# A change to a kernel

A Trainium2 kernel in Tile for eight cores. Each change is traced through the code before it is run; then its result is given, and at the end why.

## The inputs

From the reference program:

~~~python
kernel_name = 'mk_flamingo_gated_d1_seqx_r8_8b3bd0'
~~~

The reference program's inputs, by name, type and shape, before any split over the cores:

~~~text
x: bfloat16 [2, 256, 256]
ctx_512: bfloat16 [2, 512, 64]
g_xattn: bfloat16 [1]
g_ffn: bfloat16 [1]
L0_xattn_Wq: bfloat16 [256, 256]
L0_xattn_Wkv_expand: bfloat16 [512, 64]
L0_xattn_Wout: bfloat16 [256, 256]
L0_ffn_router_weight: bfloat16 [64, 256]
L0_ffn_gate_up_proj: bfloat16 [64, 256, 192]
L0_ffn_down_proj: bfloat16 [64, 96, 256]
~~~

## The kernel

This version passes the check below.

~~~python
import numpy as np
import ml_dtypes
from concourse import mybir
import concourse.bass as bass
BF = mybir.dt.bfloat16
F32 = mybir.dt.float32
F16 = mybir.dt.float16
F32R = mybir.dt.float32r
ACT = mybir.ActivationFunctionType
ALU = mybir.AluOpType
AX = mybir.AxisListType
GROUPS = [list(range(8))]
NEG = -1.0e30
def input_shard_spec():
    core = ("core_a", "core_b", "hbm")
    return {
        "x": ("core_a", ("core_b", "hbm"), None),
        "ctx_512": ("core_a", None, None),
        "L0_ffn_gate_up_proj": (core, None, None),
        "L0_ffn_down_proj": (core, None, None),
    }
SELM, THR, HM, T1 = 0, 128, 144, 148
SEL, ESEL, TRI, LOW, PERM, T2 = 0, 32, 160, 224, 288, 544
def _tables():
    p = np.arange(128)
    row = np.arange(64)
    tok = 4 * (row % 16) + row // 16
    a = np.zeros((128, T1), ml_dtypes.bfloat16)
    a[:, SELM : SELM + 128] = (p[None, :] % 32) == (p[:, None] % 32)
    thr = np.zeros((128, 2, 4), np.float32)
    for half in range(2):
        for b in range(4):
            thr[:, half, b] = 64 * b + tok[32 * half + p % 32]
    a[:, THR:HM] = thr.reshape(128, 8).view(ml_dtypes.bfloat16)
    a[:, HM:T1] = 0.25 * (((p[:, None] // 16) % 4) == np.arange(4)[None, :])
    b = np.zeros((128, T2), ml_dtypes.bfloat16)
    b[:, SEL : SEL + 32] = (p[:, None] % 32) == np.arange(32)[None, :]
    b[:, ESEL : ESEL + 128] = p[:, None] == (p // 16)[None, :]
    b[0:64, TRI : TRI + 64] = tok[:, None] <= tok[None, :]
    b[64, TRI : TRI + 64] = -128.0
    b[65, TRI : TRI + 64] = -0.5
    core = np.arange(8)
    b[:, LOW : LOW + 64] = -1.0 * (core[None, :] < core[:, None]).reshape(1, 64)
    for half in range(2):
        b[0:64, PERM + 128 * half : PERM + 128 * half + 32] = row[:, None] == tok[None, 32 * half : 32 * half + 32]
    c = np.zeros((128, 400), ml_dtypes.bfloat16)
    c[0:4, 0:128] = (p[None, :] // 32) == np.arange(4)[:, None]
    huge = np.zeros((4, 4, 68), np.float32)
    huge[:, :, 64:68] = 2.0**126 * (1 - np.eye(4))[:, None, :]
    c[0:4, 128:400] = huge.reshape(4, 272)
    return a, b, c
def kernel(tc, ins, outs):
    nc = tc.nc
    out = outs[0]
    x, ctx = ins["x"], ins["ctx_512"]
    wq, wkv, wo = ins["L0_xattn_Wq"], ins["L0_xattn_Wkv_expand"], ins["L0_xattn_Wout"]
    wr, wgu, wd = ins["L0_ffn_router_weight"], ins["L0_ffn_gate_up_proj"], ins["L0_ffn_down_proj"]
    t1, t2, t3 = _tables()
    tab1_d = nc.inline_tensor(t1, name="tab1")
    tab3_d = nc.inline_tensor(t3, name="tab3")
    tab2_d = nc.inline_tensor(t2, name="tab2")
    with (
        tc.sbuf_pool(name="sb", bufs=1) as sb,
        tc.psum_pool(name="ps", bufs=1) as ps,
        tc.manual_schedule(),
    ):
        def S(shape, dt, name):
            return sb.tile(shape, dt, name=name)
        def P(name, shape, dt, bank):
            return ps.tile(shape, dt, name=name, tag=f"bank{bank}", bufs=1)
        xh = [S([128, 8, 2, 32], BF, f"xh{h}") for h in range(2)]
        tots = S([64, 8, 1], F32, "tots")
        wv = S([8, 8, 64], BF, "wv")
        yr = S([128, 4, 9, 32], BF, "yr")
        fin = [S([128, 8, 32], BF, f"fin{t}") for t in range(4)]
        shared = [a[:] for a in xh] + [tots[:], wv[:], yr[:]] + [a[:] for a in fin]
        with tc.collective(replica_groups=GROUPS, shared_outs=shared, sems=14) as cc:
            def send(i, dst, src, **pattern):
                inc = cc.remote_dma_broadcast_einops(dst, src, remote_sem=cc.sems[i], **pattern)
                cc.wait_inc(cc.sems[i], inc, acquire=[dst])
            wm = S([128, 512], BF, "wm")
            nc.vector.memset(wm[:], 0.0)
            def warm(dst, n=1, start=False):
                for _ in range(n):
                    nc.tensor.matmul(dst, wm[:, 0:128], wm[:, 0 : dst.shape[-1]], start=start, stop=True, skip_group_check=True)
            x_s = S([64, 256], BF, "x_s")
            nc.sync.dma_start(out=x_s[:], in_=x[0, :, :])
            wq_s = S([128, 2, 256], BF, "wq_s")
            nc.scalar.dma_start(out=wq_s[:], in_=wq[:, :].rearrange("(t p) i -> p t i", p=128))
            tab1 = S([128, T1], BF, "tab1_s")
            nc.scalar.dma_start(out=tab1[:], in_=tab1_d[:, :])
            wkv_s = S([128, 4, 64], BF, "wkv_s")
            nc.sync.dma_start(out=wkv_s[:], in_=wkv[:, :].rearrange("(t p) i -> p t i", p=128))
            ctx_s = S([128, 2, 64], BF, "ctx_s")
            nc.sync.dma_start(out=ctx_s[:], in_=ctx[0, 0:256, :].rearrange("(t p) l -> p t l", p=128))
            gx_s = S([128, 2], BF, "gx_s")
            nc.sync.dma_start(out=gx_s[:, 0:1], in_=ins["g_xattn"][:].partition_broadcast(128))
            nc.sync.dma_start(out=gx_s[:, 1:2], in_=ins["g_ffn"][:].partition_broadcast(128))
            wo_s = S([128, 2, 256], BF, "wo_s")
            nc.sync.dma_start(out=wo_s[:], in_=wo[:, :].rearrange("(t p) i -> p t i", p=128))
            tab2 = S([128, T2], BF, "tab2_s")
            nc.sync.dma_start(out=tab2[:], in_=tab2_d[:, :])
            tab3 = S([128, 400], BF, "tab3_s")
            nc.sync.dma_start(out=tab3[:], in_=tab3_d[:, :])
            wr_s = S([64, 256], BF, "wr_s")
            nc.sync.dma_start(out=wr_s[:], in_=wr[:, :])
            wgu_s = S([128, 2, 2, 768], BF, "wgu_s")
            for k in range(2):
                for gu in range(2):
                    nc.sync.dma_start(
                        out=wgu_s[:, k, gu].rearrange("p (e i) -> p e i", e=8),
                        in_=wgu[:, k * 128 : (k + 1) * 128, gu * 96 : gu * 96 + 96].rearrange("e p i -> p e i"),
                    )
            wd_s = S([128, 6, 256], BF, "wd_s")
            nc.sync.dma_start(out=wd_s[:], in_=wd[:, :, :].rearrange("e i h -> (e i) h").rearrange("(p t) h -> p t h", p=128))
            ident = S([128, 128], BF, "ident")
            one = S([128, 128], BF, "one")
            nc.gpsimd.memset(one[:], 1.0)
            nc.gpsimd.affine_select(
                ident[:], one[:], [[-1, 128]], ALU.is_equal, 0.0, base=0, channel_multiplier=1
            )
            ident32 = S([32, 32], F32, "ident32")
            mhalf = S([64, 1], F32, "mhalf")
            nc.gpsimd.memset(mhalf[:], -0.5)
            st1 = S([64, 9], F32, "st1")
            st2 = [S([32, 9], F32, f"st2{X}") for X in range(2)]
            for st in [st1] + st2:
                nc.gpsimd.memset(st[:, 6:8], 0.0)
                nc.gpsimd.memset(st[:, 8:9], 256e-5)
            kio = S([128, 256], BF, "kio")
            nc.gpsimd.iota(kio[:], [[1, 256]], base=0, channel_multiplier=0, allow_small_or_imprecise_dtypes=True)
            va = S([128, 2, 4, 68], BF, "va")
            nc.gpsimd.memset(va[:, :, :, 64:68], 1.0)
            pid = nc.gpsimd.partition_id()
            nc.vector.bn_stats(st1[:, 0:6], x_s[:])
            mv1 = S([64, 2], F32, "mv1")
            nc.vector.bn_aggr(mv1[:], st1[:])
            rstd1 = S([64, 1], F32, "rstd1")
            nc.gpsimd.tensor_tensor(rstd1[:], mv1[:, 1:2], mhalf[:], ALU.pow)
            thr = S([128, 2], F32, "thr")
            nc.gpsimd.tensor_copy(
                thr[:], tab1[:, THR:HM].bitcast(F32).rearrange("p (h b) -> p h b", h=2)[:, :, bass.ds(pid % 4, 1)].rearrange("p h b -> p (h b)")
            )
            nc.gpsimd.tensor_scalar(ident32[:], ident[0:32, 0:32], -1.0, None, ALU.mult)
            m01 = S([128, 128], BF, "m01")
            nc.gpsimd.memset(m01[:], 0.0)
            nc.gpsimd.memset(m01[64:66, 0:64], 1.0)
            wt = S([128, 128], BF, "wt")
            nc.gpsimd.memset(wt[:], 0.0)
            om = [S([128, 4, 4, 16], BF, f"om{t}") for t in range(2)]
            hTr = S([128, 2, 128], F16, "hTr")
            nx = [S([128, 256], F32, f"nx{X}") for X in range(2)]
            dg = [S([128, 32], F32, f"dg{X}") for X in range(2)]
            oT = [S([128, 2, 128], BF, f"oT{X}") for X in range(2)]
            for X in range(2):
                nc.gpsimd.memset(oT[X][:], 0.0)
                nc.gpsimd.memset(dg[X][:], 0.0)
                nc.gpsimd.memset(nx[X][:], 0.0)
            nc.gpsimd.memset(hTr[:, :, 64:128], 0.0)
            low = S([64, 8], BF, "low")
            nc.gpsimd.tensor_copy(low[:], tab2[0:64, LOW : LOW + 64].rearrange("p (c r) -> p c r", c=8)[:, bass.ds(pid, 1), :].rearrange("p c r -> p (c r)"))
            mask = S([128, 2, 256], BF, "mask")
            def make_mask(half):
                nc.vector.tensor_scalar(mask[:, half, :], kio[:], thr[:, half : half + 1], NEG, ALU.is_gt, ALU.mult)
            fill = P("wm_p", [128, 512], F32, 3)[:]
            warm(fill, 6, True)
            wqT_p = [P(f"wqT_p{k}", [128, 256], BF, (5, 2)[k]) for k in range(2)]
            wkT_p = P("wkT_p", [64, 256], BF, 6)
            wvT_p = P("wvT_p", [64, 256], BF, 7)
            ctxT_p = P("ctxT_p", [64, 256], BF, 4)
            for k in range(2):
                for t in range(2):
                    nc.tensor.transpose(
                        wqT_p[k][:, t * 128 : (t + 1) * 128], wq_s[:, t, k * 128 : (k + 1) * 128], ident[:]
                    )
            for t in range(2):
                nc.tensor.transpose(wkT_p[:, t * 128 : (t + 1) * 128], wkv_s[:, t, :], ident[:])
            for t in range(2):
                nc.tensor.transpose(ctxT_p[:, t * 128 : (t + 1) * 128], ctx_s[:, t, :], ident[:])
            wkT = S([64, 256], BF, "wkT")
            wvT = S([64, 256], BF, "wvT")
            ctxT = S([64, 256], BF, "ctxT")
            wqT = [S([128, 256], BF, f"wqT{k}") for k in range(2)]
            xn = S([64, 256], BF, "xn")
            xnT = S([128, 2, 64], BF, "xnT")
            kT = [S([128, 256], BF, f"kT{t}") for t in range(2)]
            qb = [S([128, 2, 4, 32], BF, f"qb{X}") for X in range(2)]
            nc.scalar.copy(wqT[0][:], wqT_p[0][:])
            nc.vector.tensor_scalar(xn[:], x_s[:], mv1[:, 0:1], rstd1[:], ALU.subtract, ALU.mult)
            nc.scalar.copy(wkT[:], wkT_p[:])
            nc.vector.tensor_copy(wqT[1][:], wqT_p[1][:])
            xnT_p = P("xnT_p", [128, 2, 64], BF, 5)
            for k in range(2):
                nc.tensor.transpose(xnT_p[:, k, :], xn[:, k * 128 : (k + 1) * 128], ident[0:64, 0:64])
            for t in range(2):
                nc.tensor.transpose(wvT_p[:, t * 128 : (t + 1) * 128], wkv_s[:, 2 + t, :], ident[:])
            nc.scalar.copy(ctxT[:], ctxT_p[:])
            make_mask(0)
            nc.vector.tensor_copy(
                xnT[:].rearrange("p k (t j) -> p k t j", t=4), xnT_p[:].rearrange("p k (j t) -> p k t j", t=4)
            )
            make_mask(1)
            nc.scalar.copy(wvT[:], wvT_p[:])
            s_p = {}
            def add_mask(n):
                s_p[n] = P(f"s_p{n}", [128, 256], F32, n)
                rows = slice(64 * (n % 2), 64 * (n % 2) + 32)
                nc.tensor.matmul(
                    s_p[n][:], tab1[rows, SELM : SELM + 128], mask[rows, n // 4, :], start=True, stop=False, skip_group_check=True
                )
            def scores(X, i):
                rows = slice(64 * (i % 2), 64 * (i % 2) + 64)
                nc.tensor.matmul(
                    s_p[4 * X + i][:],
                    qb[X][rows, i // 2].rearrange("p a q -> p (a q)"),
                    kT[i // 2][rows, :],
                    start=False,
                    stop=True,
                    skip_group_check=True,
                )
            kT_p = [P(f"kT_p{t}", [128, 256], F32, (6, 4)[t]) for t in range(2)]
            qT_p = P("qT_p", [128, 2, 64], F32, 5)
            def keys(t):
                nc.tensor.matmul(kT_p[t][:], wkT[:, t * 128 : (t + 1) * 128], ctxT[:], start=True, stop=True)
            add_mask(0)
            add_mask(1)
            keys(0)
            for t in range(2):
                for k in range(2):
                    nc.tensor.matmul(
                        qT_p[:, t, :], wqT[k][:, t * 128 : (t + 1) * 128], xnT[:, k, :], start=(k == 0), stop=(k == 1)
                    )
            keys(1)
            v_p = P("v_p", [128, 2, 256], F32, 7)
            for kt in range(2):
                nc.tensor.matmul(v_p[:, kt, :], ctxT[:, kt * 128 : (kt + 1) * 128], wvT[:], start=True, stop=True)
            nc.scalar.copy(kT[0][:], kT_p[0][:])
            nc.scalar.copy(kT[1][:], kT_p[1][:])
            for X, t, n in ((0, 0, 1), (0, 1, 1), (1, 0, 2)):
                nc.vector.tensor_tensor(
                    qb[X][:, t : t + n],
                    qT_p[:, t : t + n, 32 * X : 32 * X + 32].unsqueeze(2).broadcast_to([128, n, 4, 32]),
                    tab1[:, HM : HM + 4].unsqueeze(1).unsqueeze(3).broadcast_to([128, n, 4, 32]),
                    ALU.mult,
                )
            tg = S([128, 2], F32, "tg")
            nc.scalar.activation(tg[:], gx_s[:], ACT.Tanh)
            nc.scalar.activation(
                va[:, :, :, 0:64], v_p[:].rearrange("p t (a c) -> p t a c", a=4), ACT.Copy, scale=tg[:, 0:1]
            )
            scores(0, 0)
            scores(0, 1)
            add_mask(2)
            add_mask(3)
            scores(0, 2)
            scores(0, 3)
            woT = S([128, 2, 256], BF, "woT")
            add_mask(4)
            add_mask(5)
            add_mask(6)
            add_mask(7)
            for i in range(4):
                scores(1, i)
            warm(s_p[7][:], 2)
            nm = [S([128, 1], F32, f"nm{n}") for n in range(8)]
            p_s = [S([128, 256], BF, f"p_s{n}") for n in range(8)]
            pT = [S([128, 2, 2, 128], BF, f"pT{n}") for n in range(4)]
            rc = [S([128, 4, 4], F32, f"rc{X}") for X in range(2)]
            y_p, o_p, pT_ps, oT_ps = {}, {}, {}, {}
            def neg_max(X, i):
                n = 4 * X + i
                nc.vector.tensor_reduce(nm[n][:], s_p[n][:], AX.X, ALU.max, negate=True)
            def exps(X, i):
                n = 4 * X + i
                nc.scalar.activation(p_s[n][:], s_p[n][:], ACT.Exp, bias=nm[n][:])
            def trans(X, m, bank):
                pT_ps[X, m] = P(f"pT_p{X}{m}", [128, 2, 2, 128], BF, bank)
                for a in range(2):
                    for kt in range(2):
                        nc.tensor.transpose(
                            pT_ps[X, m][:, a, kt, :], p_s[4 * X + 2 * m + a][:, kt * 128 : (kt + 1) * 128], ident[:]
                        )
            def trans_one(n, bank):
                p = P(f"pT_q{n}", [128, 2, 128], BF, bank)
                for kt in range(2):
                    nc.tensor.transpose(p[:, kt, :], p_s[n][:, kt * 128 : (kt + 1) * 128], ident[:])
                nc.vector.tensor_copy(pT[n // 2][:, n % 2], p[:])
            def values(X, i):
                for kt in range(2):
                    nc.tensor.matmul(
                        o_p[X][:, i, :],
                        pT[2 * X + i // 2][:, i % 2, kt, :],
                        va[:, kt, i, :],
                        start=False,
                        stop=(kt == 1),
                        skip_group_check=True,
                    )
            def clear(X, bank):
                o_p[X] = P(f"o_p{X}", [128, 4, 68], F32, bank)
                nc.tensor.matmul(
                    o_p[X][:].rearrange("p i c -> p (i c)"), tab3[:, 0:128], tab3[:, 128:400], start=True, stop=False, skip_group_check=True
                )
            def denominators(X):
                nc.vector.reciprocal(rc[X][:], o_p[X][:, :, 64:68])
            def scale_o(X):
                nc.vector.tensor_tensor(
                    om[X][:],
                    o_p[X][:, :, 0:64].rearrange("p i (a c) -> p i a c", a=4),
                    rc[X][:].unsqueeze(3).broadcast_to([128, 4, 4, 16]),
                    ALU.mult,
                )
            def project(X, bank):
                oT_ps[X] = P(f"oT_p{X}", [128, 2, 32], F32, bank)
                for t in range(2):
                    nc.tensor.matmul(
                        oT_ps[X][:, t, :],
                        om[X][:, 2 * t : 2 * t + 2].rearrange("p i a c -> p (i a c)"),
                        tab2[:, SEL : SEL + 32],
                        start=True,
                        stop=True,
                    )
            def residual(X, bank):
                y_p[X] = P(f"y_p{X}", [128, 512], F32, bank)
                nc.tensor.matmul(
                    y_p[X][:, 0:256], tab2[0:64, PERM + 128 * X : PERM + 128 * X + 128], x_s[:], start=True, stop=False
                )
            def output(X):
                for t in range(2):
                    nc.tensor.matmul(y_p[X][:, 0:256], oT[X][:, t, :], woT[:, t, :], start=False, stop=(t == 1))
            for i in range(4):
                neg_max(0, i)
                exps(0, i)
            neg_max(1, 0)
            trans(0, 0, 0)
            neg_max(1, 1)
            nc.scalar.copy(pT[0][:], pT_ps[0, 0][:])
            warm(s_p[7][:], 1)
            trans_one(2, 1)
            trans_one(3, 2)
            exps(1, 0)
            exps(1, 1)
            neg_max(1, 2)
            exps(1, 2)
            neg_max(1, 3)
            exps(1, 3)
            fill = P("fill1", [128, 512], F32, 1)[:]
            warm(fill, 1, True)
            clear(0, 3)
            for i in range(4):
                values(0, i)
            denominators(0)
            scale_o(0)
            woT_p = P("woT_p", [128, 2, 256], BF, 0)
            for t in range(2):
                for o in range(2):
                    nc.tensor.transpose(
                        woT_p[:, t, o * 128 : (o + 1) * 128], wo_s[:, o, t * 128 : (t + 1) * 128], ident[:]
                    )
            nc.scalar.copy(woT[:], woT_p[:])
            scrap = S([64, 1], F32, "scrap")
            nc.scalar.activation(scrap[:], mhalf[:], ACT.Silu)
            trans(1, 0, 4)
            residual(0, 2)
            nc.vector.tensor_copy(pT[2][:], pT_ps[1, 0][:])
            project(0, 1)
            nc.vector.tensor_copy(oT[0][:, :, 0:32], oT_ps[0][:])
            trans(1, 1, 6)
            nc.vector.tensor_copy(pT[3][:], pT_ps[1, 1][:])
            clear(1, 5)
            values(1, 0)
            values(1, 1)
            output(0)
            values(1, 2)
            values(1, 3)
            residual(1, 0)
            dummy = P("dummy", [128, 512], F32, 7)[:]
            warm(dummy, 2, True)
            mv2 = [S([32, 2], F32, f"mv2{X}") for X in range(2)]
            rstd2 = [S([32, 1], F32, f"rstd2{X}") for X in range(2)]
            hT = [S([128, 2, 32], BF, f"hT{X}") for X in range(2)]
            hT_ps = {}
            yx = [y_p[X][0:32, 0:256] for X in range(2)]
            def stats(X):
                nc.vector.bn_stats(st2[X][:, 0:6], yx[X])
            def moments(X):
                nc.vector.bn_aggr(mv2[X][:], st2[X][:])
                nc.gpsimd.tensor_tensor(rstd2[X][:], mv2[X][:, 1:2], mhalf[0:32], ALU.pow)
                nc.scalar.activation(nx[X][0:32], yx[X], ACT.Identity, bias=mv2[X][:, 0:1], scale=-1.0)
            def normal(X):
                nc.vector.tensor_scalar(dg[X][0:32], ident32[:], rstd2[X][:], None, ALU.mult)
            def turn(X, bank):
                hT_ps[X] = P(f"hT_p{X}", [128, 2, 32], F32, bank)
                for k in range(2):
                    nc.tensor.matmul(
                        hT_ps[X][:, k, :], nx[X][:, k * 128 : (k + 1) * 128].bitcast(F32R), dg[X][:].bitcast(F32R), start=True, stop=True
                    )
            def spread(X):
                def local():
                    nc.scalar.copy(hTr[:, :, 32 * X : 32 * X + 32], hT_ps[X][:])
                if X == 1:
                    local()
                nc.scalar.copy(hT[X][:], hT_ps[X][:])
                send(X, xh[X][:].rearrange("p r k c -> p r (k c)"), hT[X][:].rearrange("p k c -> p (k c)"), repeat="R p f -> S p R f")
                if X == 0:
                    local()
            def keep(X):
                x1b = S([32, 256], BF, f"x1b{X}")
                nc.scalar.copy(x1b[:], yx[X])
                send(
                    (2, 13)[X],
                    yr[:, 2 * X : 2 * X + 2, 8, :],
                    x1b[:],
                    rearrange="R (t j) (S f) -> S (R j) t f",
                    sizes={"t": 2, "f": 32},
                )
            stats(0)
            denominators(1)
            moments(0)
            scale_o(1)
            project(1, 4)
            nc.scalar.copy(oT[1][:, :, 0:32], oT_ps[1][:])
            normal(0)
            turn(0, 1)
            output(1)
            warm(dummy, 1, True)
            wrT_p = P("wrT_p", [128, 2, 64], BF, 5)
            for k in range(2):
                nc.tensor.transpose(wrT_p[:, k, :], wr_s[:, k * 128 : (k + 1) * 128], ident[0:64, 0:64])
            wrT = S([128, 2, 64], F16, "wrT")
            spread(0)
            nc.scalar.mul(wrT[:], wrT_p[:], 0.5)
            stats(1)
            moments(1)
            keep(0)
            warm(dummy, 2, True)
            wb = S([128, 512], BF, "wb")
            hrs, hs = {}, {}
            gu_ps = {}
            def gate_up(n, first=0, last=4):
                hf, i = divmod(n, 6)
                if first == 0:
                    gu_ps[n] = P(f"gu_p{n}", [128, 2, 256], F32, (1, 3, 4, 5, 6, 0)[n % 6])
                for m in range(first, last):
                    gu, k = divmod(m, 2)
                    nc.tensor.matmul(
                        gu_ps[n][:, gu, :],
                        wgu_s[:, k, gu, i::6],
                        xh[hf][:, :, k, :].rearrange("p r (t j) -> p t r j", t=2),
                        start=(k == 0),
                        stop=(k == 1),
                    )
            sgs = {}
            def gate(n):
                sgs[n] = sb.tile([128, 256], BF, name="sg", bufs=4)
                nc.scalar.activation(sgs[n][:], gu_ps[n][:, 0, :], ACT.Silu)
            ups = {}
            def gate_copy(n):
                if n % 2 == 0 or n == 1:
                    sgs[n - n % 2] = sb.tile([128, 2, 256], BF, name="sg2", bufs=3)
                    ups[n - n % 2] = sb.tile([128, 2, 256], BF, name="up2", bufs=3)
                m = n - n % 2
                nc.scalar.activation(sgs[m][:, n % 2, :], gu_ps[n][:, 0, :], ACT.Silu)
                nc.scalar.copy(ups[m][:, n % 2, :], gu_ps[n][:, 1, :])
            def hidden(n):
                if n // 2 not in hrs:
                    hrs[n // 2] = sb.tile([128, 2, 256], BF, name="hr", bufs=6)
                return hrs[n // 2]
            def mul(n):
                nc.vector.tensor_tensor(hidden(n)[:, n % 2, :], gu_ps[n][:, 1, :], sgs[n][:], ALU.mult)
            def mul1(n):
                nc.vector.tensor_tensor(hidden(n)[:, n % 2], ups[n - n % 2][:, n % 2], sgs[n - n % 2][:, n % 2], ALU.mult)
            def mul2(n, engine):
                engine.tensor_tensor(hidden(n)[:], ups[n][:], sgs[n][:], ALU.mult)
            def weigh(m, engine=nc.vector):
                hf = m // 3
                h = sb.tile([128, 2, 256], BF, name="h", bufs=6)
                engine.tensor_tensor(
                    h[:], hrs[m][:], wb[:, 256 * hf : 256 * hf + 256].unsqueeze(1).broadcast_to([128, 2, 256]), ALU.mult
                )
                hs[m] = h
            outv = out.rearrange("b s f -> (b s) f").rearrange("(p t) f -> t p f", t=4)
            def down(t, banks):
                hf, tt = divmod(t, 2)
                ys = S([128, 256], BF, f"ys{t}")
                width = 256 // len(banks)
                for a, bank in enumerate(banks):
                    yt = P(f"yt{t}{a}", [128, width], F32, bank)
                    cols = slice(a * width, a * width + width)
                    for i in (2, 3, 0, 1, 4, 5) if t > 1 else range(6):
                        nc.tensor.matmul(
                            yt[:],
                            hs[3 * hf + i // 2][:, i % 2, tt * 128 : (tt + 1) * 128],
                            wd_s[:, i, cols],
                            start=(i == (2 if t > 1 else 0)),
                            stop=(i == 5),
                        )
                    nc.scalar.copy(ys[:, cols], yt[:])
                send(5 + t, yr[:, t, 0:8, :], ys[:], rearrange="R p (S f) -> S p R f")
            def finish(t):
                zb = S([128, 32], BF, f"zb{t}")
                with nc.allow_low_precision("output dtype"):
                    nc.vector.tensor_reduce(zb[:], yr[:, t].rearrange("p r f -> p f r"), AX.X, ALU.add)
                send(9 + t, fin[t][:], zb[:], repeat="R p f -> S p R f")
                nc.sync.dma_start(out=outv[t], in_=fin[t][:].rearrange("p r f -> p (r f)"))
            gate_up(0)
            gate_up(1, 0, 2)
            normal(1)
            turn(1, 7)
            gate_up(1, 2)
            gate(0)
            spread(1)
            keep(1)
            mul(0)
            gate_up(2, 0, 2)
            lg_p = [P(f"lg_p{a}", [128, 64], F32, (7, 2)[a]) for a in range(2)]
            for a in range(2):
                for k in range(2):
                    nc.tensor.matmul(lg_p[a][:], hTr[:, k, :], wrT[:, k, :], start=(k == 0), stop=(k == 1))
            gate_up(2, 2)
            top = S([64, 8], F32, "top")
            nc.vector.max(top[:], lg_p[0][0:64])
            u = S([64, 64], F32, "u")
            nc.scalar.activation(u[:], lg_p[1][0:64], ACT.Tanh, bias=top[:, 0:1], scale=-1.0)
            lr = S([64, 64], F32, "lr")
            nc.vector.match_replace(lr[:], top[:], lg_p[0][0:64], -3.0e38)
            nc.vector.tensor_scalar(m01[0:64, 0:64], lr[:], -1.0e38, None, ALU.is_le)
            den = S([64, 64], F32, "den")
            nc.vector.tensor_scalar(den[:], u[:], 1.0, None, ALU.add)
            nc.vector.reciprocal(den[:], den[:])
            gate_up(3)
            gate_up(4, 0, 2)
            cT_p = P("cT_p", [128, 64], F32, 2)
            nc.tensor.matmul(cT_p[:], m01[:], tab2[:, TRI : TRI + 64], start=True, stop=True)
            tot = S([64, 1], F32, "tot")
            nc.vector.tensor_scalar(tot[:], cT_p[0:64, 63:64], 128.5, None, ALU.add)
            send(3, tots[:], tot[:], repeat="R p f -> S p R f")
            wun = S([64, 64], F32, "wun")
            ws = S([64, 1], F32, "ws")
            nc.vector.scalar_tensor_tensor(wun[:], den[:], -0.5, m01[0:64, 0:64], ALU.add, ALU.mult, accum_out=ws[:])
            wrc = S([64, 1], F32, "wrc")
            nc.vector.reciprocal(wrc[:], ws[:])
            nc.vector.tensor_scalar(wt[0:64, 0:64], wun[:], wrc[:], tg[0:64, 1:2], ALU.mult, ALU.mult)
            gate_copy(1)
            gate_copy(2)
            gate_copy(3)
            gate_up(4, 2)
            gate_up(5)
            mul1(1)
            mul1(2)
            gate_copy(4)
            gate_copy(5)
            gate_up(6)
            gate_up(7, 0, 2)
            wT_p = P("wT_p", [128, 128], BF, 7)
            nc.tensor.transpose(wT_p[:], wt[:], ident[:])
            gate_up(7, 2)
            off = S([64, 8], F32, "off")
            noff = S([64, 1], F32, "noff")
            nc.vector.scalar_tensor_tensor(
                off[:], tots[:].rearrange("p r c -> p (r c)"), 1.0, low[:], ALU.mult, ALU.mult, accum_out=noff[:]
            )
            wT = S([64, 64], BF, "wT")
            nc.vector.tensor_copy(wT[:], wT_p[0:64, 0:64])
            wk = S([64, 64], BF, "wk")
            nc.vector.scalar_tensor_tensor(wk[:], cT_p[0:64], noff[:], wT[:], ALU.is_le, ALU.mult)
            send(4, wv[:], wk[:], rearrange="R (S a) c -> S a R c")
            mul2(4, nc.gpsimd)
            mul1(3)
            gate(6)
            gate(7)
            mul(6)
            mul(7)
            gate_up(8)
            gate(8)
            mul(8)
            gate_up(9)
            gate(9)
            mul(9)
            gate_up(10, 0, 1)
            wb_p = P("wb_p", [128, 512], F32, 7)
            nc.tensor.matmul(
                wb_p[:],
                tab2[0:8, ESEL : ESEL + 128],
                wv[:].rearrange("a r (t j) -> a t r j", t=4),
                start=True,
                stop=True,
            )
            nc.scalar.copy(wb[:, 0:256], wb_p[:, 0:256])
            nc.scalar.copy(wb[:, 256:512], wb_p[:, 256:512])
            gate_up(10, 1)
            gate_up(11)
            weigh(0)
            weigh(1)
            weigh(2)
            weigh(3, nc.gpsimd)
            gate(10)
            gate(11)
            mul(10)
            weigh(4)
            mul(11)
            weigh(5)
            down(0, (2,))
            down(1, (7,))
            down(2, (1,))
            finish(0)
            down(3, (3, 4))
            finish(1)
            finish(2)
            finish(3)
~~~

## The check

Each version is built for the chip and then run in the instruction-level simulator with its race detector on. The run must end, and the outputs must be finite and agree with the reference within bounds. A version can fail by a data race, a semaphore race, a deadlock, NaN or inf, wrong values, a read of memory that it has not written, or a refusal by the build. The simulator fills memory that was never written with NaN and refuses most reads of bytes that still belong to an earlier tile. Tile gives a tile its slot at its first write; tiles of one tag take their slots in the order in which the code first writes them, while other ready work may be reordered; a deadlock over slots is found when the kernel is built.

## Change 1, to the kernel above

~~~diff
--- before.py
+++ after.py
@@ -85,14 +85,17 @@
                     nc.tensor.matmul(dst, wm[:, 0:128], wm[:, 0 : dst.shape[-1]], start=start, stop=True, skip_group_check=True)
             x_s = S([64, 256], BF, "x_s")
             nc.sync.dma_start(out=x_s[:], in_=x[0, :, :])
-            wq_s = S([128, 2, 256], BF, "wq_s")
-            nc.scalar.dma_start(out=wq_s[:], in_=wq[:, :].rearrange("(t p) i -> p t i", p=128))
+            wkvT = S([64, 512], BF, "wkvT")
+            wkT = wkvT[:, 0:256]
+            wvT = wkvT[:, 256:512]
+            ctxT = S([64, 256], BF, "ctxT")
+            wqT = [S([128, 256], BF, f"wqT{k}") for k in range(2)]
+            nc.scalar.dma_start_transpose(out=wkvT[:], in_=wkv[:, :])
+            nc.scalar.dma_start_transpose(out=ctxT[:], in_=ctx[0, 0:256, :])
+            for k in range(2):
+                nc.scalar.dma_start_transpose(out=wqT[k][:], in_=wq[:, 128 * k : 128 * k + 128])
             tab1 = S([128, T1], BF, "tab1_s")
             nc.scalar.dma_start(out=tab1[:], in_=tab1_d[:, :])
-            wkv_s = S([128, 4, 64], BF, "wkv_s")
-            nc.sync.dma_start(out=wkv_s[:], in_=wkv[:, :].rearrange("(t p) i -> p t i", p=128))
-            ctx_s = S([128, 2, 64], BF, "ctx_s")
-            nc.sync.dma_start(out=ctx_s[:], in_=ctx[0, 0:256, :].rearrange("(t p) l -> p t l", p=128))
             gx_s = S([128, 2], BF, "gx_s")
             nc.sync.dma_start(out=gx_s[:, 0:1], in_=ins["g_xattn"][:].partition_broadcast(128))
             nc.sync.dma_start(out=gx_s[:, 1:2], in_=ins["g_ffn"][:].partition_broadcast(128))
@@ -164,43 +167,21 @@
                 nc.vector.tensor_scalar(mask[:, half, :], kio[:], thr[:, half : half + 1], NEG, ALU.is_gt, ALU.mult)
             fill = P("wm_p", [128, 512], F32, 3)[:]
             warm(fill, 6, True)
-            wqT_p = [P(f"wqT_p{k}", [128, 256], BF, (5, 2)[k]) for k in range(2)]
-            wkT_p = P("wkT_p", [64, 256], BF, 6)
-            wvT_p = P("wvT_p", [64, 256], BF, 7)
-            ctxT_p = P("ctxT_p", [64, 256], BF, 4)
-            for k in range(2):
-                for t in range(2):
-                    nc.tensor.transpose(
-                        wqT_p[k][:, t * 128 : (t + 1) * 128], wq_s[:, t, k * 128 : (k + 1) * 128], ident[:]
-                    )
-            for t in range(2):
-                nc.tensor.transpose(wkT_p[:, t * 128 : (t + 1) * 128], wkv_s[:, t, :], ident[:])
-            for t in range(2):
-                nc.tensor.transpose(ctxT_p[:, t * 128 : (t + 1) * 128], ctx_s[:, t, :], ident[:])
-            wkT = S([64, 256], BF, "wkT")
-            wvT = S([64, 256], BF, "wvT")
-            ctxT = S([64, 256], BF, "ctxT")
-            wqT = [S([128, 256], BF, f"wqT{k}") for k in range(2)]
             xn = S([64, 256], BF, "xn")
             xnT = S([128, 2, 64], BF, "xnT")
             kT = [S([128, 256], BF, f"kT{t}") for t in range(2)]
             qb = [S([128, 2, 4, 32], BF, f"qb{X}") for X in range(2)]
-            nc.scalar.copy(wqT[0][:], wqT_p[0][:])
             nc.vector.tensor_scalar(xn[:], x_s[:], mv1[:, 0:1], rstd1[:], ALU.subtract, ALU.mult)
-            nc.scalar.copy(wkT[:], wkT_p[:])
-            nc.vector.tensor_copy(wqT[1][:], wqT_p[1][:])
             xnT_p = P("xnT_p", [128, 2, 64], BF, 5)
             for k in range(2):
                 nc.tensor.transpose(xnT_p[:, k, :], xn[:, k * 128 : (k + 1) * 128], ident[0:64, 0:64])
-            for t in range(2):
-                nc.tensor.transpose(wvT_p[:, t * 128 : (t + 1) * 128], wkv_s[:, 2 + t, :], ident[:])
-            nc.scalar.copy(ctxT[:], ctxT_p[:])
             make_mask(0)
             nc.vector.tensor_copy(
                 xnT[:].rearrange("p k (t j) -> p k t j", t=4), xnT_p[:].rearrange("p k (j t) -> p k t j", t=4)
             )
             make_mask(1)
-            nc.scalar.copy(wvT[:], wvT_p[:])
+            tg = S([128, 2], F32, "tg")
+            nc.scalar.activation(tg[:], gx_s[:], ACT.Tanh)
             s_p = {}
             def add_mask(n):
                 s_p[n] = P(f"s_p{n}", [128, 256], F32, n)
@@ -222,18 +203,18 @@
             qT_p = P("qT_p", [128, 2, 64], F32, 5)
             def keys(t):
                 nc.tensor.matmul(kT_p[t][:], wkT[:, t * 128 : (t + 1) * 128], ctxT[:], start=True, stop=True)
-            add_mask(0)
-            add_mask(1)
             keys(0)
             for t in range(2):
                 for k in range(2):
                     nc.tensor.matmul(
                         qT_p[:, t, :], wqT[k][:, t * 128 : (t + 1) * 128], xnT[:, k, :], start=(k == 0), stop=(k == 1)
                     )
+            add_mask(0)
+            add_mask(1)
             keys(1)
             v_p = P("v_p", [128, 2, 256], F32, 7)
             for kt in range(2):
-                nc.tensor.matmul(v_p[:, kt, :], ctxT[:, kt * 128 : (kt + 1) * 128], wvT[:], start=True, stop=True)
+                nc.tensor.matmul(v_p[:, kt, :], ctxT[:, kt * 128 : (kt + 1) * 128], wvT, start=True, stop=True)
             nc.scalar.copy(kT[0][:], kT_p[0][:])
             nc.scalar.copy(kT[1][:], kT_p[1][:])
             for X, t, n in ((0, 0, 1), (0, 1, 1), (1, 0, 2)):
@@ -243,8 +224,6 @@
                     tab1[:, HM : HM + 4].unsqueeze(1).unsqueeze(3).broadcast_to([128, n, 4, 32]),
                     ALU.mult,
                 )
-            tg = S([128, 2], F32, "tg")
-            nc.scalar.activation(tg[:], gx_s[:], ACT.Tanh)
             nc.scalar.activation(
                 va[:, :, :, 0:64], v_p[:].rearrange("p t (a c) -> p t a c", a=4), ACT.Copy, scale=tg[:, 0:1]
             )
~~~

### Trace

1. Hunks in order.
 - Hunk 1 drops the loads of `wq_s`, `wkv_s` and `ctx_s`. It adds `wkvT` [64,512] with views `wkT` and `wvT`, and moves `ctxT` [64,256] and `wqT[k]` [128,256] up. Four `nc.scalar.dma_start_transpose` calls fill them from HBM.
 - Hunk 2 drops the PSUM tiles `wqT_p` (banks 5, 2), `wkT_p` (6), `wvT_p` (7), `ctxT_p` (4), their PE transposes and their copies. It places `tg` and its Tanh after `make_mask(1)`.
 - Hunk 3 moves `add_mask(0)` and `add_mask(1)` (banks 0, 1) behind `keys(0)` and the q matmuls, and passes `wvT` without `[:]`.
 - Hunk 4 removes the old place of `tg`.

2. Contents of `wqT`. The old chain put `wq_s[p,t,i] = wq[128t+p, i]`, and the transpose wrote column `t*128+p` of `wqT_p[k]` from `wq_s[:, t, k*128:(k+1)*128]`. So `wqT[k][i, r] = wq[r, 128k+i]`. The new source `wq[:, 128*k : 128*k+128]` is [256,128] and its transpose is [128,256] with the same formula. For k=0 the columns are 0..127, for k=1 they are 128..255. The reader `wqT[k][:, t*128:(t+1)*128]` still contracts 128 inner columns with `xnT[:, k, :]` as before. Equal.

3. Contents of `wkvT`. Old `wkT` column `t*128+p` came from `wkv_s[:, t]`, that is row `128t+p` for t=0,1 (rows 0..255). Old `wvT` came from `wkv_s[:, 2+t]`, rows 256..511. The new `wkvT[c, r] = wkv[r, c]` has r 0..511, so `wkvT[:, 0:256]` is K and `wkvT[:, 256:512]` is V. Row counts agree: 4 blocks of 128 make 512. `ctxT[l, r] = ctx[0, r, l]` with r 0..255 matches the old two blocks as well.

4. Are the views usable where a tile stood? `wkT[:, t*128:(t+1)*128]` slices an access pattern into [64,128], starting at elements 0 and 128. `wvT` is passed whole as [64,256], starting at element 256, or byte 512, aligned to bf16. Dim 0 steps one row of the tensor. Both operands of `keys` and of `v_p` start at partition 0 with K=64, so the row groups agree. All uses of `wkT` and `wvT` in the printed code are these; a view with `[:]` omitted is right because it is already a pattern.

5. Is a DMA transpose legal here? The Trainium skill's DMA page asks for issue from SP or ACT, an SBUF destination, 2-byte data, a partition dim that is a multiple of 16, and 32-byte SBUF alignment. Issue is from `nc.scalar`. The sources were loaded before by plain HWDGE copies into BF tiles, and that queue cannot cast, so they are bf16. Row counts are 512, 256 and 256; destination partitions 64, 64 and 128: all multiples of 16. Row sizes of 1024 and 512 bytes do not disturb alignment of whole tiles; the destinations are whole tiles, not the `wvT` half.

6. Is a source with free dim 64 a refusal? `wkv[:, :]` and `ctx[0,0:256,:]` have 64 columns, under the xbar tile's 128. The same page says software can fall back to a rearranged access pattern for such DRAM inputs, slow but working. If every element becomes a descriptor, `wkvT` has 64*512 = 32768 elements; with k=16 that is 2048 per engine plus the completion, far below 65,535. `ctxT` gives 1024. The `wq` slices have exactly 128 columns and can use the hardware path. Whether the builder demands a special permission for the fallback is not printed, so this remains a residual risk and not a finding.

7. Can two transposes corrupt each other? The hazard is between different descriptor streams. All four are on the ACT queue, one stream, and no other transpose DMA exists in the kernel: `nc.tensor.transpose` is a PE instruction. The plain loads on SP beside them need nothing.

8. Transposes against remote writes. The Trainium skill's page on hangs warns of a hard DMA hang when a core's transposes overlap remote writes. The first write is `send(0, ...)` in `spread(0)`. Its source `hT[0]` depends on `output(0)`, which descends through `om`, `p_s`, `s_p`, `kT` and `qb` from `wkT`, `ctxT` and `wqT`; V enters through `va`. So each core's own sends follow all of its own four transposes by data. Tile also serializes transposes against remote-DMA sends. Could a faster core's write arrive while a slower core transposes? No printed line orders that, but the condition is a cycle. Each core in it would have to be sending while its own transpose is in flight, or, in the SEngine form, some sender must transpose. The data chain excludes a sending core with transposes left, so the cycle cannot close.

9. Who orders the first reads? PE reads `wkT`, `ctxT` and `wqT` straight after DMA writes. Each DMA and each matmul is a traced access of a Tile tile, so the RAW edge becomes a wait on the DMA completion, through the view of `wkvT` as well, since the view carries its tensor. The removed ACT and DVE copies take their waits with them, and nothing else read those PSUM tiles.

10. PSUM tags after the removal.
 - Bank 5 goes `xnT_p`, `qT_p`, `s_p5`; bank 6 `kT_p0`, `s_p6`; bank 4 `kT_p1`, `s_p4`; bank 7 `v_p`, `s_p7`; bank 2 starts at `s_p2`; bank 3 `wm_p`, `s_p3`; banks 0 and 1 start at `s_p0`, `s_p1`.
 - `qT_p` waits for the DVE copy of `xnT_p`, which depends on `xn`. `s_p4` waits for the ACT copy of `kT_p1`, and `s_p7` for the `va` activation. None of these copies waits on a later PE instruction.

11. Moved masks. `add_mask(0)` reads `tab1` and `mask` rows 0..31, `add_mask(1)` rows 64..95, both written by `make_mask(0)` before. They stay before `scores(0, 0)` and `scores(0, 1)`, and each opens its own bank with `start=True`; `keys(1)` and `v_p` are in banks 4 and 7, so no bits of banks 0 or 1 are cleared between. `scores` with `start=False` therefore adds onto the mask.

12. ACT order with the moved Tanh. `tg` waits for `gx_s`, loaded on SP by DMAs with no dependency on ACT. ACT then copies `kT[0]`, `kT[1]` and runs the `va` activation with `tg[:, 0:1]`. `tg` is written once, before both readers (`va` and the later `wt` scale). No cycle arises. `tab1` is issued after the transposes on ACT, which only delays the `thr` copy and the masks.

13. Leftover names. `wq_s`, `wkv_s` and `ctx_s` have no reader left. `ident` still serves `xnT_p`, `wo_s`, `wr_s`, `wt` and the probability transposes. Space shrinks, since the staging tiles vanish.

14. Weighing. Values match by index, the banks chain without a cycle, and the transposes form one stream that ends before the core's sends. The riskiest new access is the 64-column `dma_start_transpose`, closed as far as the skill goes by the fallback for small DRAM inputs. The forecast is a pass, with a builder refusal as the main alternative.

Verdict before the run: it passes the check (chance of passing: 71 in 100).

### Result

The version failed with a data race.

~~~text
   bass_rust.RaceCondition: Serialization hazard on a cycle of cores: each core sends the next a remote DMA, all can be in flight at once, and on each core one crossbar transpose can be in flight together with the DMA that arrives and the one it sends.
   core 0 > core 1: I-112 (complete once core 1's semaphore $255 >= 14); core 1's transpose I-124 (complete once core 1's semaphore $123 >= 16)
   core 1 > core 0: I-112 (complete once core 0's semaphore $255 >= 8); core 0's transpose I-124 (complete once core 0's semaphore $123 >= 16)
~~~

## Trying a fix

The message pairs remote DMA I-112, sent both ways between cores 0 and 1, with transpose I-124 on each. I-112 counts on $255 (14 on core 1, 8 on core 0). It is numbered before I-124, while every `send` in the code comes much later, so it is likely the ready signal raised when `tc.collective` opens. Step 8 took `send(0, ...)` as the first remote write and missed it. Change 1 puts `dma_start_transpose` inside the block, where nothing waits for that signal to land at the peer. A repair must put each core's signal after its own four transposes. Issuing them before the block does so only if the signal waits, so one element of each result is also written into shared `tots`, which must be settled before peers may write it.

~~~diff
--- before.py
+++ after.py
@@ -75,4 +75,15 @@
         fin = [S([128, 8, 32], BF, f"fin{t}") for t in range(4)]
         shared = [a[:] for a in xh] + [tots[:], wv[:], yr[:]] + [a[:] for a in fin]
+        wkvT = S([64, 512], BF, "wkvT")
+        wkT = wkvT[:, 0:256]
+        wvT = wkvT[:, 256:512]
+        ctxT = S([64, 256], BF, "ctxT")
+        wqT = [S([128, 256], BF, f"wqT{k}") for k in range(2)]
+        nc.scalar.dma_start_transpose(out=wkvT[:], in_=wkv[:, :])
+        nc.scalar.dma_start_transpose(out=ctxT[:], in_=ctx[0, 0:256, :])
+        for k in range(2):
+            nc.scalar.dma_start_transpose(out=wqT[k][:], in_=wq[:, 128 * k : 128 * k + 128])
+        for k, done in enumerate((wkvT, ctxT, wqT[0], wqT[1])):
+            nc.vector.tensor_copy(tots[:, k, :], done[0:64, 0:1])
         with tc.collective(replica_groups=GROUPS, shared_outs=shared, sems=14) as cc:
             def send(i, dst, src, **pattern):
@@ -86,13 +97,4 @@
             x_s = S([64, 256], BF, "x_s")
             nc.sync.dma_start(out=x_s[:], in_=x[0, :, :])
-            wkvT = S([64, 512], BF, "wkvT")
-            wkT = wkvT[:, 0:256]
-            wvT = wkvT[:, 256:512]
-            ctxT = S([64, 256], BF, "ctxT")
-            wqT = [S([128, 256], BF, f"wqT{k}") for k in range(2)]
-            nc.scalar.dma_start_transpose(out=wkvT[:], in_=wkv[:, :])
-            nc.scalar.dma_start_transpose(out=ctxT[:], in_=ctx[0, 0:256, :])
-            for k in range(2):
-                nc.scalar.dma_start_transpose(out=wqT[k][:], in_=wq[:, 128 * k : 128 * k + 128])
             tab1 = S([128, T1], BF, "tab1_s")
             nc.scalar.dma_start(out=tab1[:], in_=tab1_d[:, :])
~~~

Each copy waits for one transpose, and the signal that offers `tots` to the peers should wait for the copies. A core then sends nothing while its own transposes are in flight, so no cycle closes. All eight columns of `tots` are overwritten by `send(3, ...)` before `off` reads them, so values stay. The risks are a refusal of a shared tile written before the block, a signal that does not follow those writes, and a fault hidden so far. Chance of passing: 79 in 100.

The patched version was refused by the build.

~~~text
[INTERNAL_ERROR] [NCC_INLA001] Unhandled exception with message: === BIR verification failed ===
Reason: Instruction output is consumed by FP32r matmult I-399 but is not rounded to FP32r
Instruction: I-397
Opcode: TensorScalarPtr
Instruction Source: (TensorScalarPtr: I-397)Source Kernel "test_kernel:timed_kernel"File "kernel.py",line 371
~~~

### A second try, on top of the first

The report of cores 0 and 1 is gone, and a build refusal that it hid now shows. I-397 is a TensorScalarPtr whose output feeds the FP32r matmult I-399. The only such pair in the code is `normal`, which writes `dg[X]` as F32, and `turn`, which reads it through `.bitcast(F32R)`. A bitcast renames the bytes and rounds nothing. `nx[X]`, written as F32 by the Identity activation and read by the same matmul, has the same slip. Neither try touched these lines, and the starting kernel passed with them, so a build step that differs once DMA transposes are present is likely. A repair can round both operands, or read them as the F32 they are. The latter needs one line in `turn` and covers both halves.

~~~diff
--- before.py
+++ after.py
@@ -374,5 +374,5 @@
                 for k in range(2):
                     nc.tensor.matmul(
-                        hT_ps[X][:, k, :], nx[X][:, k * 128 : (k + 1) * 128].bitcast(F32R), dg[X][:].bitcast(F32R), start=True, stop=True
+                        hT_ps[X][:, k, :], nx[X][:, k * 128 : (k + 1) * 128], dg[X][:], start=True, stop=True
                     )
             def spread(X):
~~~

With both operands F32, no FP32r matmult is left, so the rounding rule has nothing to refuse. Shapes, banks and dependencies are unchanged, the output was F32 already, and the product can only be closer to the reference. The fence through `tots` stays. The remaining risk is a further refusal or a value fault from the 64-column transposes, since no run has yet shown the outputs. Chance of passing: 77 in 100.

The patched version passed the check.

The run confirms both repairs together, though the patched version was not run on a chip. The race is cured, but the `tots` copies were not tested alone and may add order; they hold VectorE, `wm` included, behind the transposes. FP32r is given up. "Neither try touched these lines" is false: the second edits `turn`. "A repair must" is too strong: transposes could follow the signals' arrival. The "build step" is a guess, and "a build refusal that it hid" is wrong: each version is built before it is run, and change 1, with the same `normal` and `turn`, ended in the race detector's report, so it had not met the refusal. The fence copies not "one element of each result" but one element in each of 64 partitions. "Can only be closer to the reference" is unproven, since the run shows only that the outputs stay within bounds.

## Why change 1 failed

One rule decides change 1, and a second one the refusal of the first try. The Trainium skill's page on debugging hangs asks that a core's crossbar transposes be kept apart from the remote writes that it sends or receives, and counts writes that only raise a semaphore. Before change 1 the kernel had no DMA transpose, so the opening of the collective had nothing to meet. By that page a chip could be harmed: a hard DMA hang, measured on trn2 with remote DMAs between cores sharing an HBM stack. The cycle condition is called a working model, and this kernel was not run on a chip.

The second rule is the build's: what an arithmetic instruction such as I-397 writes for an FP32r matmul to read must have been rounded to FP32r by it. The starting kernel passed with the same `normal` and `turn`, and nothing printed shows why it was not refused. With F32 operands in `turn` the rule no longer applies.

The trace in hindsight. Step 8 went wrong: "The first write is `send(0, ...)` in `spread(0)`." It counted only the printed `send` calls and assumed that opening `tc.collective` with `shared_outs` sends nothing. The rule it cited covers semaphore-only writes, and peers may not push into `xh` before its owner is ready, so a signal at the opening was to be expected.

The data-chain argument holds for `send(0)` but cannot cover earlier traffic, so "the cycle cannot close" did not follow. Its sentence that Tile serializes transposes against remote-DMA sends did not keep the opening's traffic apart from transposes traced after it. Step 14 repeats the false closure ("ends before the core's sends") and ranks the 64-column shape as riskiest. That shape was not the fault: the patched version keeps all four transposes and passes.

The FP32r refusal lay in lines that change 1 leaves alone and that had passed before, so the trace had no printed ground to expect it. Step 12 has a small slip that did not decide the case: the later load of `tab1` does not delay only "the `thr` copy and the masks", since the `qb` products read `tab1` too. The index steps recount correctly.

To carry over. When a change adds a DMA crossbar transpose to a kernel with a collective, list every remote write that can be in flight with it, including the signals sent when the collective opens. Check that the transposes and those writes, the core's own sends and its peers' arriving ones, are ordered so that no cycle of cores or of SEngines can close.
